# A change to a kernel

A Trainium2 kernel in raw Bass. Each change is traced through the code before it is run; then its result is given, and at the end why.

## The inputs

The reference program's inputs, by name, type and shape:

~~~text
x: float32 [16, 256, 256]
itok_B_0_6: int32 [16]
L0_cond_down_w: float32 [8, 256, 128]
L0_cond_down_b: float32 [8, 128]
L0_cond_up_w: float32 [8, 128, 256]
L0_cond_up_b: float32 [8, 256]
L0_cond_ln_g: float32 [8, 256]
L0_cond_ln_b: float32 [8, 256]
L0_ffn_gate_w: float32 [256, 8]
L0_ffn_gate_b: float32 [8]
L0_ffn_sh_w1: float32 [256, 1024]
L0_ffn_sh_b1: float32 [1024]
L0_ffn_sh_w2: float32 [1024, 256]
L0_ffn_sh_b2: float32 [256]
L0_ffn_ew1: float32 [8, 256, 1024]
L0_ffn_eb1: float32 [8, 1024]
L0_ffn_ew2: float32 [8, 1024, 256]
L0_ffn_eb2: float32 [8, 256]
~~~

## The kernel

This version passes the check below. Parts that the changes do not touch are left out, as marked.

~~~python
import concourse.bass as bass
from concourse import mybir
from contextlib import ExitStack
F32 = mybir.dt.float32
F16 = mybir.dt.float16
I32 = mybir.dt.int32
U32 = mybir.dt.uint32
ALU = mybir.AluOpType
ACT = mybir.ActivationFunctionType
AX = mybir.AxisListType
ABSMAX = bass.bass_isa.ReduceOp.absmax
B, S, D = 16, 256, 256
NE, I = 8, 1024
P = 128
NT = B * S // P
TS = 256
NX = (2 * B * S - NE) // TS + NE
SLOTS = NX * TS
EXPMASK = 0x7F800000
TINY = 1e-30
GR = 16
class Lane:
    def __init__(self, sem):
        self.sem, self.done, self.queue, self.passed = sem, 0, [], {}
    def wait(self, *tokens):
        for token in tokens:
            if token is None:
                continue
            sem, value = token
            if self.passed.get(id(sem), 0) < value:
                self.passed[id(sem)] = value
                self.queue.append(lambda eng, s=sem, v=value: eng.wait_ge(s, v))
    def do(self, make):
        self.done += 1
        self.queue.append(lambda eng, s=self.sem: make(eng).then_inc(s, 1))
        return (self.sem, self.done)
    def more(self, make):
        self.queue.append(lambda eng: make(eng))
    def dma(self, slot, make):
        slot[1] += 16
        self.queue.append(lambda eng, s=slot[0]: make(eng).then_inc(s, 16))
        return (slot[0], slot[1])
    def play(self, eng):
        for step in self.queue:
            step(eng)
def adaln_moe(nc, x, ids, wpack, vecs, gnb, gate_w, gate_b, w1, w2, b1, b2, out):
    ctx = ExitStack()
    with ctx:
        def sb(name, shape, dt):
            return ctx.enter_context(nc.sbuf_tensor(name, shape, dt))
        def sem(name):
            return ctx.enter_context(nc.semaphore(name))
        def slot(name):
            return [sem(name), 0]
        xs_d = nc.dram_tensor("xs_sorted", (SLOTS, D), F32, kind="Internal").ap()
        ys_d = nc.dram_tensor("ys_sorted", (SLOTS, D), F32, kind="Internal").ap()
        ws_d = nc.dram_tensor("w_split", (NE, 2, P, 2 * 2048), F16, kind="Internal").ap()
        prm_d = nc.dram_tensor("prm", (NE, P, 16), F32, kind="Internal").ap()
        pe, act, dve, pool, sp = (Lane(sem(n)) for n in ("pe_n", "act_n", "dve_n", "pool_n", "sp_n"))
        acc = sb("acc", [P, NT, D], F32)
        xl = sb("xl", [P, NT, D], F32)
        xTh = sb("xTh", [P, B, 2 * TS], F16)
        xTl = sb("xTl", [P, B, 2 * TS], F16)
        wsh = sb("wsh", [P, 2, 2, 2048], F16)
        wreg = sb("wreg", [P, 8192], F32)
        stage01 = sb("stage01", [P, 2, 2048], F32)
        ereg = sb("ereg", [P, 4096], F32)
        hf = sb("hf", [P, 4, 512], F32)
        hh = sb("hh", [P, 2, 2048], F16)
        hl = sb("hl", [P, 2, 2048], F16)
        b2s = sb("b2s", [P, D], F32)
        prm = sb("prm_t", [P, 3, 16], F32)
        prms = sb("prms", [P, 16], F32)
        prmw = sb("prmw", [P, 2, 16], F32)
        ident = sb("ident", [P, P], F32)
        tri = sb("tri", [P, P], F32)
        ones = sb("ones", [P, P], F32)
        gw = sb("gw", [P, 2, NE], F32)
        gb = sb("gb", [P, NE], F32)
        gnb_t = sb("gnb_t", [P, 32], F32)
        b1t = sb("b1t", [P, NE + 1, 8], F32)
        mxs = sb("mxs", [P, NE + 3], F32)
        mxa = sb("mxa", [P, NE + 3], F32)
        sm = sb("sm", [P, 24], F32)
        idt = sb("idt", [1, B], I32)
        etab = sb("etab", [1, NX + 1], I32)
        st = sb("st", [P, 3, 2, 6], F32)
        mv = sb("mv", [P, 3, 2, 2], F32)
        rs = sb("rs", [P, 3, 5, 2], F32)
        wt = sb("wt", [P, 2, NT], F32)
        pos = sb("pos", [P, 2, NT], I32)
        stage = [stage01[:, 0, :], stage01[:, 1, :], ereg[:, 0:2048], ereg[:, 2048:4096]]
        xg = ereg[:, 0:1024].rearrange("p (s j d) -> p s j d", s=2, j=2)
        xgh = ereg[:, 1024:1536].bitcast(F16).rearrange("p (s n) -> p s n", s=2)
        xgl = ereg[:, 1536:2048].bitcast(F16).rearrange("p (s n) -> p s n", s=2)
        yo = ereg[:, 2048:3072].rearrange("p (s j d) -> p s j d", s=2, j=2)
        b2t = ereg[:, 3072:3840].rearrange("p (s d) -> p s d", s=3)
        def views(at, width, n):
            return [wreg[:, a:a + width] for a in range(at, at + n * width, width)]
        wpk = views(0, 513, 3)
        xT = views(1540, 512, 2)
        zT = views(2564, 256, 2)
        yb = views(3076, 512, 3)
        xlT = views(4612, 512, 2)
        vec = wreg[0:1, 5636:5636 + 9 * D].rearrange("p (s n) -> p s n", s=3)
        rt = views(0, 256, 3)
        we = wreg[:, :].bitcast(F16).rearrange("p (s m h n) -> p s m h n", s=2, m=2, h=2)
        hv = hf[:, :, :].rearrange("p a b -> p (a b)")
        yg = xl[:, :, :].rearrange("p (r two) d -> p r two d", two=2)
        H = [ctx.enter_context(nc.psum_tensor(f"H{i}", [P, 512], F32)) for i in range(4)]
        Y = [ctx.enter_context(nc.psum_tensor(f"Y{i}", [P, 512], F32)) for i in range(2)]
        T = [ctx.enter_context(nc.psum_tensor(f"T{i}", [P, 512], F32)) for i in range(2)]
        PG = H[3]
        d_small, d_ids, d_zero, d_sc = slot("d_small"), slot("d_ids"), slot("d_zero"), slot("d_sc")
        d_x = [slot(f"d_x{i}") for i in range(B)]
        d_wp = [slot(f"d_wp{i}") for i in range(3)]
        d_st = [slot(f"d_st{i}") for i in range(4)]
        d_ws = [slot(f"d_ws{i}") for i in range(6)]
        d_pw = [slot(f"d_pw{i}") for i in range(2)]
        d_w1 = [slot(f"d_w1{i}") for i in range(2)]
        d_w2 = [slot(f"d_w2{i}") for i in range(2)]
        d_xg = [slot(f"d_xg{i}") for i in range(2)]
        d_pr = [slot(f"d_pr{i}") for i in range(3)]
        d_ys = [slot(f"d_ys{i}") for i in range(2)]
        d_g = [slot(f"d_g{i}") for i in range(GR)]
        d_out = slot("d_out")
        t_zero = dve.do(lambda e: e.memset(xl[:, 24:32, :], 0.0))
        dve.do(lambda e: e.memset(prmw[:, :, :], 0.0))
        zrows = xl[:, 24:32, :].rearrange("p a n -> p (a n)")
        xs_v = xs_d.rearrange("(p a) d -> p (a d)", p=P)
        n0 = SLOTS * D // P
        clears = list(range(0, n0, 2048))
        t_xs0 = [None]
        def clear_rows():
            if clears:
                a = clears.pop(0)
                n = min(2048, n0 - a)
                act.wait(t_zero)
                t_xs0[0] = act.dma(d_zero, lambda e: e.dma_start(xs_v[:, a:a + n], zrows[:, 0:n]))
        t_ids = sp.dma(d_ids, lambda e: e.dma_start(idt[:, :], ids.rearrange("(a b) -> a b", a=1)))
        t_x = [None] * B
        def load_x(b):
            t_x[b] = sp.dma(d_x[b], lambda e: e.dma_start(
                acc[:, 2 * b:2 * b + 2, :], x[b].rearrange("(j p) d -> p j d", p=P)))
        t_wp = [None] * B
        free_wp = [(), (), ()]
        def load_tables(b):
            sp.wait(*free_wp[b % 3])
            def both(e):
                r = e.value_load(idt[0:1, b:b + 1], min_val=0, max_val=NE - 1)
                e.dma_start(wpk[b % 3], wpack[bass.ds(r, 1), :, :].rearrange("a p n -> p (a n)"))\
                 .then_inc(d_wp[b % 3][0], 16)
                return e.dma_start(vec[0:1, b % 3, :], vecs[bass.ds(r, 1), :])
            d_wp[b % 3][1] += 16
            t_wp[b] = sp.dma(d_wp[b % 3], both)
        t_stage = {}
        free_stage = [(), (), (), ()]
        units = [(NE, 0), (NE, 1)] + [(e, m) for e in range(NE) for m in range(2)]
        def load_stage(u):
            ex, m = units[u]
            sp.wait(*free_stage[u % 4])
            src = w1[ex].rearrange("(k p) n -> p k n", p=P) if m == 0 else w2[ex].rearrange("(k p) n -> p k n", p=P)
            dst = stage[u % 4].rearrange("p (k n) -> p k n", k=2 if m == 0 else 8)
            t_stage[u] = sp.dma(d_st[u % 4], lambda e: e.dma_start(dst, src))
        load_x(0)
        sp.wait(t_ids)
        load_tables(0)
        for dst, src in ((gnb_t[:, :], gnb.rearrange("t e (a c) -> (t e a) c", c=32)),
                         (b1t[:, :, :], b1.rearrange("e (c p) -> p e c", p=P)),
                         (gw[:, :, :], gate_w.rearrange("(k p) e -> p k e", p=P)),
                         (gb[:, :], gate_b.rearrange("(a e) -> a e", a=1).broadcast_to([P, NE])),
                         (b2s[:, :], b2[NE:NE + 1, :].broadcast_to([P, D]))):
            t_small = sp.dma(d_small, lambda e, d=dst, s=src: e.dma_start(d, s, allow_slow_non_contiguous=True))
        load_x(1)
        load_tables(1)
        load_tables(2)
        load_stage(0)
        for b in range(2, 6):
            load_x(b)
        for u in range(1, 4):
            load_stage(u)
        t_m = pool.do(lambda e: e.memset(ident[:, :], 0.0))
        t_m = pool.do(lambda e: e.memset(ones[:, :], 1.0))
        pool.wait(t_m)
        t_id = pool.do(lambda e: e.affine_select(out=ident[:, :], in_=ident[:, :], compare_op=ALU.not_equal,
                                                 fill=1.0, base=0, pattern=[[-1, P]], channel_multiplier=1))
        t_tri = pool.do(lambda e: e.affine_select(out=tri[:, :], in_=ones[:, :], compare_op=ALU.is_gt,
                                                  fill=0.0, base=0, pattern=[[1, P]], channel_multiplier=-1))
        XS, XI, XM = sm[:, 0:1], sm[:, 1:2], sm[:, 2:3]
        HI_, TMP, WI, HB = sm[:, 3:4], sm[:, 4:5], sm[:, 5:6], sm[:, 6:7]
        def d1(make):
            t = dve.do(make)
            dve.wait(t)
            return t
        def pow2(src, inverse, scale):
            d1(lambda e: e.tensor_scalar(TMP.bitcast(I32), src.bitcast(I32), EXPMASK, None, ALU.bitwise_and))
            d1(lambda e: e.tensor_scalar(inverse, TMP, TINY, 2.0 ** -14, ALU.max, ALU.mult))
            return d1(lambda e: e.reciprocal(scale, inverse))
        dve.wait(t_small)
        dve.do(lambda e: e.tensor_reduce(mxs[:, 0:NE + 1], b1t[:, :, :], AX.X, ALU.max, apply_absolute_value=True))
        dve.do(lambda e: e.memset(mxs[:, NE + 1:NE + 3], 0.0))
# ... lines 202 to 204 left out
        t_mxs = dve.do(lambda e: e.tensor_reduce(mxs[64:128, NE + 2:NE + 3], gnb_t[64:128, :], AX.X, ALU.max,
                                                 apply_absolute_value=True))
        pool.wait(t_mxs)
        t_mxa = pool.do(lambda e: e.partition_all_reduce(mxa[:, :], mxs[:, :], P, ABSMAX))
        dve.wait(t_mxa)
        d1(lambda e: e.tensor_scalar(XM, mxa[:, NE + 1:NE + 2], 16.0, mxa[:, NE + 2:NE + 3], ALU.mult, ALU.add))
        XN = sm[:, 7:8]
# ... lines 212 to 216 left out
        def unit_max(u):
            part = sm[:, 8 + u % 2:9 + u % 2]
            if units[u][1] == 0:
                dve.wait(t_stage[u])
                t = dve.do(lambda e: e.tensor_reduce(part, stage[u % 4], AX.X, ALU.max, apply_absolute_value=True))
            else:
                unit_out_free(u)
                act.wait(t_stage[u])
                t = act.do(lambda e: e.activation(unit_dst(u)[:, 0, :], stage[u % 4], ACT.Abs, accum_out=part))
            pool.wait(t)
            t_bound[u] = pool.do(lambda e: e.partition_all_reduce(sm[:, 10 + u % 2:11 + u % 2], part, P, ABSMAX))
        U1 = 6
        def unit_out_free(u):
            if u >= U1:
                act.wait(*phase1_over)
            if u >= U1 + 4:
                act.wait(t_store[u - 4])
            elif 4 <= u < U1:
                act.wait(t_store[u - 2])
        def unit_dst(u):
            ex, m = units[u]
            if ex == NE:
                return wsh[:, m, :, :]
            if u < U1:
                return (hh, hl)[u % 2][:, :, :]
            return we[:, u % 4 // 2, u % 2, :, :]
        def unit_prm(u):
            ex, _ = units[u]
            return prms if ex == NE else prmw[:, ex % 2, :]
# ... lines 246 to 262 left out
        def unit_high(u):
            hi = unit_dst(u)[:, 0, :]
            unit_out_free(u)
            act.wait(t_scale[u], t_stage[u])
            t_high[u] = act.do(lambda e: e.activation(hi, stage[u % 4], ACT.Copy, scale=sm[:, 12 + u % 2:13 + u % 2]))
        def unit_low(u):
            hi, lo = unit_dst(u)[:, 0, :], unit_dst(u)[:, 1, :]
            dve.wait(t_high[u])
            t_lo[u] = dve.do(lambda e: e.scalar_tensor_tensor(lo, stage[u % 4], sm[:, 12 + u % 2:13 + u % 2], hi,
                                                              ALU.mult, ALU.subtract))
            free_stage[u % 4] = (t_lo[u],)
            if u + 4 < len(units):
                load_stage(u + 4)
            if u >= 2:
                unit_store(u)
        t_store, t_pwst, t_bound, t_scale, t_high = {}, {}, {}, {}, {}
        def unit_store(u):
            ex, m = units[u]
            sp.wait(t_lo[u])
            t_store[u] = sp.dma(d_ws[4 + u % 2 if u < U1 else u % 4], lambda e: e.dma_start(
                ws_d[ex, m, :, :], unit_dst(u).rearrange("p h n -> p (h n)")))
            if m == 1:
                sp.wait(t_prmw[ex])
                t_pwst[ex] = sp.dma(d_pw[ex % 2], lambda e: e.dma_start(prm_d[ex, :, :], prmw[:, ex % 2, :]))
        def v3(n, w=NE):
            return hv[:, n * 256:n * 256 + NT * w].rearrange("p (i e) -> p i e", e=w)
        L, MX, IX, M1, M2, MM, EX, SC = (v3(n) for n in range(8))
        r_iota = sb("r_iota", [P, NE], F32)
        r_iotat = sb("r_iotat", [1, NX], F32)
        i_t = sb("i_t", [P, NX], I32)
        ixf = sb("ixf", [P, NT, 2], F32)
        rw = sb("rw", [P, 4, NT], F32)
        ce = sb("ce", [P, 6, NE], F32)
        ci = sb("ci", [P, 2, NE], I32)
        posf = sb("posf", [P, 2, NT], F32)
        ge = sb("ge", [1, NX, NE], F32)
        ef = sb("ef", [1, 2, NX], F32)
        t = pool.do(lambda e: e.iota(i_t[:, :], pattern=[[1, NX]], base=0, channel_multiplier=0))
        dve.wait(t)
        d1(lambda e: e.tensor_copy(r_iota[:, :], i_t[:, 0:NE]))
        d1(lambda e: e.tensor_copy(r_iotat[:, :], i_t[0:1, :]))
        def bc(ap, shape):
            return ap.broadcast_to(shape)
        tk = {}
        def before(name, b):
            return None if b < 0 else tk[name, b]
        def p1_transpose(b):
            pe.wait(t_x[b], t_id)
            pe.wait(before("xT", b - 1))
            for j in range(2):
                for k in range(2):
                    f = pe.do if (j, k) == (1, 1) else pe.more
                    t = f(lambda e, j=j, k=k: e.transpose(T[0][:, k * 256 + j * P:k * 256 + (j + 1) * P],
                                                          acc[:, 2 * b + j, k * P:(k + 1) * P], ident[:, :]))
            tk["tx", b] = t
            act.wait(t, before("z", b - 2))
            tk["xT", b] = act.do(lambda e: e.activation(xT[b % 2], T[0][:, :], ACT.Copy))
        def p1_down(b):
            pe.wait(t_wp[b], tk["xT", b], before("zT", b - 1))
            for k in range(2):
                f = pe.do if k else pe.more
                t = f(lambda e, k=k: e.matmul(H[0][:, 0:256], wpk[b % 3][:, k * P:(k + 1) * P],
                                              xT[b % 2][:, k * 256:(k + 1) * 256], start=k == 0, stop=k == 1))
            tk["z", b] = t
            act.wait(t, before("yp", b - 2))
            tk["zT", b] = act.do(lambda e: e.activation(zT[b % 2], H[0][:, 0:256], ACT.Relu,
                                                        bias=wpk[b % 3][:, 512:513]))
        def p1_up(b):
            pe.wait(tk["zT", b], before("y", b - 2), t_id)
            for j in range(2):
                o = Y[b % 2][:, j * D:(j + 1) * D]
                pe.more(lambda e, j=j, o=o: e.matmul(o, zT[b % 2][:, j * P:(j + 1) * P], wpk[b % 3][:, 256:512],
                                                     start=True, stop=False))
                f = pe.do if j else pe.more
                t = f(lambda e, o=o: e.matmul(o, ones[0:1, :], vec[0:1, b % 3, 0:D], start=False, stop=True))
            tk["yp", b] = t
            dve.wait(t, before("xl", b - 3), t_x[b])
            tk["y", b] = d1(lambda e: e.tensor_tensor(
                yb[b % 3], Y[b % 2][:, :], acc[:, 2 * b:2 * b + 2, :].rearrange("p j d -> p (j d)"), ALU.add))
            pool.wait(tk["y", b], tk["tx", b], t_small)
            tk["b2s", b] = pool.do(lambda e: e.tensor_tensor(
                acc[:, 2 * b:2 * b + 2, :], acc[:, 2 * b:2 * b + 2, :],
                b2s[:, :].unsqueeze(1).broadcast_to([P, 2, D]), ALU.add))
            for j in range(2):
                t = dve.do(lambda e, j=j: e.bn_stats(st[:, b % 3, j, :], yb[b % 3][:, j * D:(j + 1) * D]))
            dve.wait(t)
            for j in range(2):
                t = dve.do(lambda e, j=j: e.bn_aggr(mv[:, b % 3, j, :], st[:, b % 3, j, :]))
            dve.wait(t)
            r = rs[:, b % 3, :, :]
            tk["var", b] = dve.do(lambda e: e.tensor_scalar(r[:, 0, :], mv[:, b % 3, :, 1], 1e-5, None, ALU.add))
        def p1_gain(b):
            pe.wait(t_wp[b], t_id, before("xl", b - 2))
            tk["gb", b] = pe.do(lambda e: e.matmul(H[1 + b % 2][:, :], ones[0:1, :], vec[0:1, b % 3, D:3 * D],
                                                   start=True, stop=True))
            free_wp[b % 3] = (tk["yp", b], tk["gb", b], tk["zT", b])
        def p1_sqrt(b):
            r = rs[:, b % 3, :, :]
            act.wait(tk["var", b])
            tk["sd", b] = act.do(lambda e: e.activation(r[:, 1, :], r[:, 0, :], ACT.Sqrt))
        def p1_norm(b):
            r = rs[:, b % 3, :, :]
            dve.wait(tk["sd", b])
            d1(lambda e: e.reciprocal(r[:, 2, :], r[:, 1, :]))
            d1(lambda e: e.tensor_tensor(r[:, 3, :], r[:, 2, :], r[:, 2, :], ALU.mult))
            d1(lambda e: e.tensor_tensor(r[:, 3, :], r[:, 3, :], r[:, 0, :], ALU.mult))
            d1(lambda e: e.tensor_scalar(r[:, 3, :], r[:, 3, :], -0.5, 1.5, ALU.mult, ALU.add))
            d1(lambda e: e.tensor_tensor(r[:, 4, :], r[:, 2, :], r[:, 3, :], ALU.mult))
            dve.wait(tk["gb", b], t_xs0[0] if b >= 12 else None)
            for j in range(2):
                t = dve.do(lambda e, j=j: e.scalar_tensor_tensor(
                    yb[b % 3][:, j * D:(j + 1) * D], yb[b % 3][:, j * D:(j + 1) * D], mv[:, b % 3, j, 0:1],
                    H[1 + b % 2][:, 0:D], ALU.subtract, ALU.mult))
            dve.wait(t)
            for j in range(2):
                t = dve.do(lambda e, j=j: e.scalar_tensor_tensor(
                    xl[:, 2 * b + j, :], yb[b % 3][:, j * D:(j + 1) * D], r[:, 4, j:j + 1],
                    H[1 + b % 2][:, D:2 * D], ALU.mult, ALU.add))
            tk["xl", b] = t
            pool.wait(t, tk["b2s", b])
            tk["acc", b] = pool.do(lambda e: e.tensor_tensor(
                acc[:, 2 * b:2 * b + 2, :], acc[:, 2 * b:2 * b + 2, :], xl[:, 2 * b:2 * b + 2, :], ALU.add))
        def p1_split(b):
            pe.wait(tk["xl", b], before("xlT", b - 1))
            for j in range(2):
                for k in range(2):
                    f = pe.do if (j, k) == (1, 1) else pe.more
                    t = f(lambda e, j=j, k=k: e.transpose(T[1][:, k * 256 + j * P:k * 256 + (j + 1) * P],
                                                          xl[:, 2 * b + j, k * P:(k + 1) * P], ident[:, :]))
            act.wait(t, before("lg", b - 2), before("xlo", b - 2))
            tk["xlT", b] = act.do(lambda e: e.activation(xlT[b % 2], T[1][:, :], ACT.Copy))
        def p1_high(b):
            act.wait(tk["xlT", b], t_xs)
            tk["xhi", b] = act.do(lambda e: e.activation(xTh[:, b, :], xlT[b % 2], ACT.Copy, scale=XS))
        def p1_low(b):
            dve.wait(tk["xhi", b])
            tk["xlo", b] = dve.do(lambda e: e.scalar_tensor_tensor(xTl[:, b, :], xlT[b % 2], XS, xTh[:, b, :],
                                                                   ALU.mult, ALU.subtract))
        def p1_logits(b):
            pe.wait(tk["xlT", b], t_small, before("L", b - 1))
            for j in range(2):
                for k in range(2):
                    f = pe.do if (j, k) == (1, 1) else pe.more
                    i = 2 * b + j
                    t = f(lambda e, i=i, j=j, k=k: e.matmul(
                        PG[:, i * NE:(i + 1) * NE], xlT[b % 2][:, k * 256 + j * P:k * 256 + (j + 1) * P],
                        gw[:, k, :], start=k == 0, stop=k == 1))
            tk["lg", b] = t
        def at(s, lag, *stages):
            if 0 <= s - lag < B:
                for stage_ in stages:
                    stage_(s - lag)
        def p1_top(b):
            dve.wait(tk["lg", b], t_small)
            tk["L", b] = d1(lambda e: e.tensor_tensor(
                L[:, 2 * b:2 * b + 2, :], PG[:, 2 * b * NE:(2 * b + 2) * NE].rearrange("p (i e) -> p i e", e=NE),
                bc(gb[:, :].unsqueeze(1), [P, 2, NE]), ALU.add))
            for i in (2 * b, 2 * b + 1):
                t = dve.do(lambda e, i=i: e.max(MX[:, i, :], L[:, i, :]))
            dve.wait(t)
            for i in (2 * b, 2 * b + 1):
                t = dve.do(lambda e, i=i: e.max_index(IX[:, i, :].bitcast(U32), MX[:, i, :], L[:, i, :]))
            tk["top", b] = t
        for s in range(B + 8):
            at(s, 7, p1_top)
            at(s, 4, p1_norm)
            at(s, 5, p1_split)
            at(s, 2, p1_up)
            at(s, 1, p1_down)
            at(s, 5, p1_high)
            if s + 6 < B:
                load_x(s + 6)
            at(s, 0, p1_transpose)
            at(s, 3, p1_gain)
            if 3 <= s < B:
                load_tables(s)
            at(s, 6, p1_logits)
            at(s, 2, p1_sqrt)
            at(s, 5, p1_low)
            if s >= 4:
                clear_rows()
            u, odd = divmod(s - 2, 2)
            if odd and 0 <= u < U1:
                unit_scale(u)
                unit_high(u)
            if not odd:
                if 0 <= u - 1 < U1:
                    unit_low(u - 1)
                if 0 <= u < U1:
                    unit_max(u)
        phase1_over += [(l.sem, l.done) for l in (pe, act, pool, dve)]
        NS = 9
        tiles = [("s", b) for b in range(NS)] + [("e", t) for t in range(NX)] + [("s", b) for b in range(NS, B)]
        first_e, last_e = NS, NS + NX - 1
        K = {}
        def prior(name, k, *c):
            if k < 0 or (name in ("t", "xs", "ys") and tiles[k][0] == "s"):
                return None
            return K[(name, k) + c]
        hh_free = (t_store[U1 - 2], t_store[U1 - 1])
        def operands(k):
            kind, n = tiles[k]
            if kind == "s":
                W = [[wsh[:, m, h, :] for h in range(2)] for m in range(2)]
                return xTh[:, n, :], xTl[:, n, :], W, prms, (tk["xlo", n], t_lo[0], t_lo[1], t_prmw[NE])
            W = [[we[:, k % 2, m, h, :] for h in range(2)] for m in range(2)]
            return xgh[:, k % 2, :], xgl[:, k % 2, :], W, prm[:, k % 3, :], (K["xs", k], K["w1", k])
        def gemm1(k):
            xh, xlo, W, _, ready = operands(k)
            pe.wait(*ready)
            for c in range(4):
                pe.wait(prior("a", k - 1, c), *((t_L,) if k == 0 and c == 3 else ()))
                for half in range(2):
                    col = (2 * c + half) * P
# ... lines 477 to 484 left out
        def activate(k, between):
            kind, n = tiles[k]
            _, _, _, pr, ready = operands(k)
            for c in range(4):
                act.wait(K["h", k, c], prior("lo", k - 1, c), *((K["p", k],) if kind == "e" else ready),
                         *((t_route,) if k == 0 else ()))
                for half in range(2):
# ... lines 492 to 498 left out
                if kind == "s" and c % 2:
                    act.wait(ta, *free)
                    t = act.do(lambda e, c=c, dst=dst: e.activation(hh[:, k % 2, dst], hf[:, c, :], ACT.Copy,
                                                                    scale=pr[:, 9:10]))
                    dve.wait(*free)
                else:
                    dve.wait(ta, *free)
                    if kind == "e":
                        dve.wait(K["p", k])
                    t = dve.do(lambda e, c=c, dst=dst: e.tensor_scalar(hh[:, k % 2, dst], hf[:, c, :], pr[:, 9:10],
                                                                       None, ALU.mult))
                dve.wait(t)
                K["lo", k, c] = dve.do(lambda e, c=c, dst=dst: e.scalar_tensor_tensor(
                    hl[:, k % 2, dst], hf[:, c, :], pr[:, 9:10], hh[:, k % 2, dst], ALU.mult, ALU.subtract))
                between(4 * k + c)
        shp = [P, NT, NE]
        t_L = tk["L", B - 1]
        dve.wait(tk["top", B - 1])
        d1(lambda e: e.tensor_copy(ixf[:, :, :], IX[:, :, 0:2].bitcast(U32)))
        for q, M in enumerate((M1, M2)):
            t = dve.do(lambda e, q=q, M=M: e.tensor_tensor(M, bc(ixf[:, :, q:q + 1], shp),
                                                           bc(r_iota[:, :].unsqueeze(1), shp), ALU.is_equal))
        dve.wait(t)
        t_M = d1(lambda e: e.tensor_tensor(MM, M1, M2, ALU.add))
        gemm1(0)
        pe.wait(t_M, t_tri)
        MMf = hv[:, 5 * 256:6 * 256]
        pe.more(lambda e: e.matmul(T[0][:, 0:256], tri[:, :], MMf, start=True, stop=True))
        t_rank = pe.do(lambda e: e.matmul(T[0][:, 256:512], ones[:, :], MMf, start=True, stop=True))
        d1(lambda e: e.tensor_tensor(SC, L, bc(MX[:, :, 0:1], shp), ALU.subtract))
        t = d1(lambda e: e.tensor_tensor(rw[:, 0, :].unsqueeze(2), MX[:, :, 1:2], MX[:, :, 0:1], ALU.subtract))
        act.wait(t)
        t = act.do(lambda e: e.activation(EX, SC, ACT.Exp))
# ... lines 532 to 534 left out
        TOT = rt[2].rearrange("p (i e) -> p i e", e=NE)
# ... lines 536 to 545 left out
        for h in (1, 2, 4):
            dve.do(lambda e, a=a, c=c, h=h: e.tensor_tensor(ce[:, c, h:], ce[:, a, h:], ce[:, a, :NE - h], ALU.add))
            d1(lambda e, a=a, c=c, h=h: e.tensor_copy(ce[:, c, :h], ce[:, a, :h]))
            a, c = c, (c + 1 if a == 0 else (2 if c == 1 else 3))
        cum = ce[:, a, :]
        d1(lambda e: e.tensor_tensor(ce[:, 4, :], cum, ce[:, 0, :], ALU.subtract))
        d1(lambda e: e.tensor_scalar(ce[:, 5, :], ce[:, 4, :], float(TS), None, ALU.mult))
        d1(lambda e: e.tensor_tensor(A, A, TOT, ALU.subtract))
        d1(lambda e: e.tensor_tensor(A, A, bc(ce[:, 5, :].unsqueeze(1), shp), ALU.add))
        d1(lambda e: e.tensor_tensor(A, A, T[0][:, 0:256].rearrange("p (i e) -> p i e", e=NE), ALU.add))
        for q, M in enumerate((M1, M2)):
            d1(lambda e, M=M: e.tensor_tensor(M, M, A, ALU.mult))
            d1(lambda e, q=q, M=M: e.reduce_sum(posf[:, q, :], M, AX.X))
        t_pos = d1(lambda e: e.tensor_copy(pos[:, :, :], posf[:, :, :]))
        sh2 = [1, NX, NE]
        d1(lambda e: e.tensor_tensor(ge[:, :, :], bc(r_iotat[:, :].unsqueeze(2), sh2),
                                     bc(cum[0:1, :].unsqueeze(1), sh2), ALU.is_ge))
        d1(lambda e: e.reduce_sum(ef[:, 0, :], ge[:, :, :], AX.X))
        d1(lambda e: e.tensor_scalar(ef[:, 1, :], ef[:, 0, :], float(NE - 1), None, ALU.min))
        t_etab = d1(lambda e: e.tensor_copy(etab[:, 0:NX], ef[:, 1, :]))
        dve.wait(t_ex)
        d1(lambda e: e.reduce_sum(rw[:, 2, :], EX, AX.X))
        d1(lambda e: e.reciprocal(rw[:, 2, :], rw[:, 2, :]))
        d1(lambda e: e.tensor_tensor(rw[:, 1, :], rw[:, 1, :], rw[:, 2, :], ALU.mult))
        d1(lambda e: e.tensor_tensor(rw[:, 3, :], rw[:, 2, :], rw[:, 1, :], ALU.add))
        d1(lambda e: e.tensor_scalar(rw[:, 3, :], rw[:, 3, :], 1e-9, None, ALU.add))
        d1(lambda e: e.reciprocal(rw[:, 3, :], rw[:, 3, :]))
        d1(lambda e: e.tensor_tensor(wt[:, 0, :], rw[:, 2, :], rw[:, 3, :], ALU.mult))
        t_route = d1(lambda e: e.tensor_tensor(wt[:, 1, :], rw[:, 1, :], rw[:, 3, :], ALU.mult))
        phase1_over += [t_route, t_rank]
        assert not clears
        assert not clears
        pool.wait(t_pos, t_xs0[0], *[(l.sem, l.done) for l in (pool,)])
        pool_scatter = []
        for i in range(NT):
# ... lines 581 to 584 left out
        def scatter(n):
            for _ in range(n):
                if pool_scatter:
                    i, q = pool_scatter.pop(0)
                    t_sc[0] = pool.dma(d_sc, lambda e, i=i, q=q: e.indirect_dma_start(
                        xs_d, bass.IndirectOffsetOnAxis(pos[:, q, i:i + 1], 0), xl[:, i, :], None))
        def load_expert(k, what):
# ... lines 592 to 594 left out
            def weights(m, dst, slot_):
                def make(e):
                    r = e.value_load(etab[0:1, n:n + 1], min_val=0, max_val=NE - 1)
                    return e.dma_start(dst, ws_d[bass.ds(r, 1), m, :, :].rearrange("a p n -> p (a n)"))
                return sp.dma(slot_, make)
            sp.wait(t_etab, *t_store.values(), *t_pwst.values())
            if what == "w1":
                sp.wait(prior("g1", k - 2))
                K["w1", k] = weights(0, we[:, k % 2, 0, :, :].rearrange("p h n -> p (h n)"), d_w1[k % 2])
            elif what == "w2":
                sp.wait(prior("g2", k - 2))
                K["w2", k] = weights(1, we[:, k % 2, 1, :, :].rearrange("p h n -> p (h n)"), d_w2[k % 2])
            elif what == "x":
                sp.wait(prior("t", k - 2), t_sc[0])
                K["x", k] = sp.dma(d_xg[k % 2], lambda e: e.dma_start(
                    xg[:, k % 2, :, :], xs_d[n * TS:(n + 1) * TS, :].rearrange("(j p) d -> p j d", p=P)))
            else:
                sp.wait(prior("ev", k - 3))
                d_pr[k % 3][1] += 16
                def make(e):
                    r = e.value_load(etab[0:1, n:n + 1], min_val=0, max_val=NE - 1)
                    e.dma_start(prm[:, k % 3, :], prm_d[bass.ds(r, 1), :, :].rearrange("a p n -> p (a n)"))\
                     .then_inc(d_pr[k % 3][0], 16)
                    return e.dma_start(b2t[:, k % 3, :], b2[bass.ds(r, 1), :].broadcast_to([P, D]))
                K["p", k] = sp.dma(d_pr[k % 3], make)
        def turn(k):
            if tiles[k][0] != "e":
                return
            pe.wait(K["x", k], prior("xs", k - 2), *(T_free if k < first_e + 2 else ()))
            for j in range(2):
                for q in range(2):
# ... lines 626 to 635 left out
        def gemm2(k):
            kind, n = tiles[k]
            _, _, W, pr, _ = operands(k)
            pe.wait(K["lo", k, 3], prior("ev", k - 2))
            if kind == "e":
                pe.wait(K["w2", k])
            for j in range(2):
                for ch in range(8):
# ... lines 644 to 653 left out
            if kind == "s":
                dve.wait(tk["acc", n])
                a = acc[:, 2 * n:2 * n + 2, :].rearrange("p j d -> p (j d)")
                K["ev", k] = dve.do(lambda e: e.scalar_tensor_tensor(a, Y[k % 2][:, :], pr[:, 10:11], a,
# ... lines 658 to 663 left out
        def store_rows(k):
            n = tiles[k][1]
            sp.wait(K["ev", k])
            K["ys", k] = sp.dma(d_ys[k % 2], lambda e: e.dma_start(
                ys_d[n * TS:(n + 1) * TS, :].rearrange("(j p) d -> p j d", p=P), yo[:, k % 2, :, :]))
# ... lines 669 to 682 left out
        G = {}
        def gather(i):
            r = i % GR
            pool.wait(K["ys", last_e], K["ys", last_e - 1], G.get(("o", i - GR)), t_sc[0])
            for q in range(2):
                G["g", i] = pool.dma(d_g[r], lambda e, q=q: e.indirect_dma_start(
                    yg[:, r, q, :], None, ys_d, bass.IndirectOffsetOnAxis(pos[:, q, i:i + 1], 0)))
        def finish(i):
            r = i % GR
            dve.wait(G["g", i], K["ev", sh_of[i // 2]], t_route)
            d1(lambda e: e.scalar_tensor_tensor(acc[:, i, :], yg[:, r, 0, :], wt[:, 0, i:i + 1], acc[:, i, :],
                                                ALU.mult, ALU.add))
            t = d1(lambda e: e.scalar_tensor_tensor(acc[:, i, :], yg[:, r, 1, :], wt[:, 1, i:i + 1], acc[:, i, :],
                                                    ALU.mult, ALU.add))
            G["o", i] = t
            sp.wait(t)
            G["out"] = sp.dma(d_out, lambda e: e.dma_start(
                out[i // 2, (i % 2) * P:(i % 2 + 1) * P, :], acc[:, i, :]))
# ... lines 701 to 734 left out
        for i in range(NT):
            if ("g", i) not in G:
                gather(i)
            if ("o", i) not in G:
                finish(i)
        sp.wait(G["out"])
        block = ctx.enter_context(nc.Block())
        block.sync(sp.play)
# ... lines 743 to 746 left out
def kernel(**inputs):
# ... lines 748 to 767 left out
    for name, a in lay.items():
        arrays[f"in_{name}"] = np.ascontiguousarray(a)
        args.append(nc.dram_tensor(f"in_{name}", a.shape, mybir.dt.from_np(a.dtype), kind="ExternalInput").ap())
    args.append(nc.dram_tensor("out_y", (B, S, D), F32, kind="ExternalOutput").ap())
# ... lines 772 to 775 left out
~~~

## The check

Each version is built for the chip and then run in the instruction-level simulator with its race detector on. The run must end, and the outputs must be finite and agree with the reference within bounds. A version can fail by a data race, a semaphore race, a deadlock, NaN or inf, wrong values, a read of memory that it has not written, or a refusal by the build. The simulator fills memory that was never written with NaN and refuses most reads of bytes that still belong to an earlier tile. The race detector takes semaphore waits and drains, with what follows from them, as order. Queue order serves between TensorE's matmuls and transposes, except in the row-tile case below; on another engine it does not order a compute instruction's write after an earlier compute instruction's read, whatever the distance. It also counts as data races, when nothing orders them, two engines on one PSUM bank and 32-partition quadrant, reads included; two matmuls from different row tiles of one tiling mode into one bank and quadrant; and two Pool instructions in which different Q7 cores both read or both write the same 16 partitions, the cores being counted from each operand's start partition. A wait on an engine's compute instruction covers its earlier compute instructions. Most reads of SBUF or PSUM bytes last written under another tensor's name are refused, padding included.

## Change 1, to the kernel above

~~~diff
--- before.py
+++ after.py
@@ -72,6 +72,7 @@
         prm = sb("prm_t", [P, 3, 16], F32)
         prms = sb("prms", [P, 16], F32)
         prmw = sb("prmw", [P, 2, 16], F32)
+        zT = sb("zT", [P, 2, D], F32)
         ident = sb("ident", [P, P], F32)
         tri = sb("tri", [P, P], F32)
         ones = sb("ones", [P, P], F32)
@@ -99,11 +100,12 @@
             return [wreg[:, a:a + width] for a in range(at, at + n * width, width)]
         wpk = views(0, 513, 3)
         xT = views(1540, 512, 2)
-        zT = views(2564, 256, 2)
-        yb = views(3076, 512, 3)
-        xlT = views(4612, 512, 2)
-        vec = wreg[0:1, 5636:5636 + 9 * D].rearrange("p (s n) -> p s n", s=3)
+        yb = views(2564, 512, 3)
+        xlT = wreg[:, 4100:4612]
+        row = views(4612, 3 * D, 2)
+        vec = views(6148, 2 * D, 3)
         rt = views(0, 256, 3)
+        small = views(768, 1024, 1)[0]
         we = wreg[:, :].bitcast(F16).rearrange("p (s m h n) -> p s m h n", s=2, m=2, h=2)
         hv = hf[:, :, :].rearrange("p a b -> p (a b)")
         yg = xl[:, :, :].rearrange("p (r two) d -> p r two d", two=2)
@@ -114,6 +116,7 @@
         d_small, d_ids, d_zero, d_sc = slot("d_small"), slot("d_ids"), slot("d_zero"), slot("d_sc")
         d_x = [slot(f"d_x{i}") for i in range(B)]
         d_wp = [slot(f"d_wp{i}") for i in range(3)]
+        d_row = [slot(f"d_row{i}") for i in range(2)]
         d_st = [slot(f"d_st{i}") for i in range(4)]
         d_ws = [slot(f"d_ws{i}") for i in range(6)]
         d_pw = [slot(f"d_pw{i}") for i in range(2)]
@@ -142,17 +145,20 @@
         def load_x(b):
             t_x[b] = sp.dma(d_x[b], lambda e: e.dma_start(
                 acc[:, 2 * b:2 * b + 2, :], x[b].rearrange("(j p) d -> p j d", p=P)))
-        t_wp = [None] * B
-        free_wp = [(), (), ()]
-        def load_tables(b):
-            sp.wait(*free_wp[b % 3])
-            def both(e):
+        t_wp, t_row = [None] * B, [None] * B
+        free_wp, free_row = [None] * 3, [None] * 2
+        def load_adapter(b):
+            sp.wait(free_wp[b % 3])
+            def make(e):
                 r = e.value_load(idt[0:1, b:b + 1], min_val=0, max_val=NE - 1)
-                e.dma_start(wpk[b % 3], wpack[bass.ds(r, 1), :, :].rearrange("a p n -> p (a n)"))\
-                 .then_inc(d_wp[b % 3][0], 16)
-                return e.dma_start(vec[0:1, b % 3, :], vecs[bass.ds(r, 1), :])
-            d_wp[b % 3][1] += 16
-            t_wp[b] = sp.dma(d_wp[b % 3], both)
+                return e.dma_start(wpk[b % 3], wpack[bass.ds(r, 1), :, :].rearrange("a p n -> p (a n)"))
+            t_wp[b] = sp.dma(d_wp[b % 3], make)
+        def load_row(b):
+            sp.wait(free_row[b % 2])
+            def make(e):
+                r = e.value_load(idt[0:1, b:b + 1], min_val=0, max_val=NE - 1)
+                return e.dma_start(row[b % 2][0:1, :], vecs[bass.ds(r, 1), :])
+            t_row[b] = sp.dma(d_row[b % 2], make)
         t_stage = {}
         free_stage = [(), (), (), ()]
         units = [(NE, 0), (NE, 1)] + [(e, m) for e in range(NE) for m in range(2)]
@@ -164,7 +170,8 @@
             t_stage[u] = sp.dma(d_st[u % 4], lambda e: e.dma_start(dst, src))
         load_x(0)
         sp.wait(t_ids)
-        load_tables(0)
+        load_adapter(0)
+        load_row(0)
         for dst, src in ((gnb_t[:, :], gnb.rearrange("t e (a c) -> (t e a) c", c=32)),
                          (b1t[:, :, :], b1.rearrange("e (c p) -> p e c", p=P)),
                          (gw[:, :, :], gate_w.rearrange("(k p) e -> p k e", p=P)),
@@ -172,8 +179,9 @@
                          (b2s[:, :], b2[NE:NE + 1, :].broadcast_to([P, D]))):
             t_small = sp.dma(d_small, lambda e, d=dst, s=src: e.dma_start(d, s, allow_slow_non_contiguous=True))
         load_x(1)
-        load_tables(1)
-        load_tables(2)
+        load_adapter(1)
+        load_row(1)
+        load_adapter(2)
         load_stage(0)
         for b in range(2, 6):
             load_x(b)
@@ -288,19 +296,27 @@
             return hv[:, n * 256:n * 256 + NT * w].rearrange("p (i e) -> p i e", e=w)
         L, MX, IX, M1, M2, MM, EX, SC = (v3(n) for n in range(8))
         r_iota = sb("r_iota", [P, NE], F32)
-        r_iotat = sb("r_iotat", [1, NX], F32)
         i_t = sb("i_t", [P, NX], I32)
-        ixf = sb("ixf", [P, NT, 2], F32)
-        rw = sb("rw", [P, 4, NT], F32)
-        ce = sb("ce", [P, 6, NE], F32)
-        ci = sb("ci", [P, 2, NE], I32)
-        posf = sb("posf", [P, 2, NT], F32)
-        ge = sb("ge", [1, NX, NE], F32)
-        ef = sb("ef", [1, 2, NX], F32)
+        carve = [0]
+        def scratch(*shape, parts=P, dt=F32):
+            n = 1
+            for d_ in shape:
+                n *= d_
+            a = small[0:parts, carve[0]:carve[0] + n]
+            carve[0] += n
+            a = a if dt == F32 else a.bitcast(dt)
+            return a if len(shape) == 1 else a.rearrange("p (a b) -> p a b", b=shape[1])
+        r_iotat = scratch(NX, parts=1)
+        ixf = scratch(NT, 2)
+        rw = scratch(4, NT)
+        ce = scratch(6, NE)
+        ci = scratch(2, NE, dt=I32)
+        posf = scratch(2, NT)
+        ge = scratch(NX, NE, parts=1)
+        ef = scratch(2, NX, parts=1)
         t = pool.do(lambda e: e.iota(i_t[:, :], pattern=[[1, NX]], base=0, channel_multiplier=0))
         dve.wait(t)
         d1(lambda e: e.tensor_copy(r_iota[:, :], i_t[:, 0:NE]))
-        d1(lambda e: e.tensor_copy(r_iotat[:, :], i_t[0:1, :]))
         def bc(ap, shape):
             return ap.broadcast_to(shape)
         tk = {}
@@ -325,24 +341,18 @@
                                               xT[b % 2][:, k * 256:(k + 1) * 256], start=k == 0, stop=k == 1))
             tk["z", b] = t
             act.wait(t, before("yp", b - 2))
-            tk["zT", b] = act.do(lambda e: e.activation(zT[b % 2], H[0][:, 0:256], ACT.Relu,
+            tk["zT", b] = act.do(lambda e: e.activation(zT[:, b % 2, :], H[0][:, 0:256], ACT.Relu,
                                                         bias=wpk[b % 3][:, 512:513]))
         def p1_up(b):
             pe.wait(tk["zT", b], before("y", b - 2), t_id)
             for j in range(2):
                 o = Y[b % 2][:, j * D:(j + 1) * D]
-                pe.more(lambda e, j=j, o=o: e.matmul(o, zT[b % 2][:, j * P:(j + 1) * P], wpk[b % 3][:, 256:512],
-                                                     start=True, stop=False))
                 f = pe.do if j else pe.more
-                t = f(lambda e, o=o: e.matmul(o, ones[0:1, :], vec[0:1, b % 3, 0:D], start=False, stop=True))
-            tk["yp", b] = t
-            dve.wait(t, before("xl", b - 3), t_x[b])
-            tk["y", b] = d1(lambda e: e.tensor_tensor(
-                yb[b % 3], Y[b % 2][:, :], acc[:, 2 * b:2 * b + 2, :].rearrange("p j d -> p (j d)"), ALU.add))
-            pool.wait(tk["y", b], tk["tx", b], t_small)
-            tk["b2s", b] = pool.do(lambda e: e.tensor_tensor(
-                acc[:, 2 * b:2 * b + 2, :], acc[:, 2 * b:2 * b + 2, :],
-                b2s[:, :].unsqueeze(1).broadcast_to([P, 2, D]), ALU.add))
+                t = f(lambda e, j=j, o=o: e.matmul(o, zT[:, b % 2, j * P:(j + 1) * P], wpk[b % 3][:, 256:512],
+                                                   start=True, stop=True))
+            tk["yp", b] = free_wp[b % 3] = t
+            dve.wait(t, tk["xb", b])
+            tk["y", b] = d1(lambda e: e.tensor_tensor(yb[b % 3], Y[b % 2][:, :], yb[b % 3], ALU.add))
             for j in range(2):
                 t = dve.do(lambda e, j=j: e.bn_stats(st[:, b % 3, j, :], yb[b % 3][:, j * D:(j + 1) * D]))
             dve.wait(t)
@@ -351,11 +361,18 @@
             dve.wait(t)
             r = rs[:, b % 3, :, :]
             tk["var", b] = dve.do(lambda e: e.tensor_scalar(r[:, 0, :], mv[:, b % 3, :, 1], 1e-5, None, ALU.add))
-        def p1_gain(b):
-            pe.wait(t_wp[b], t_id, before("xl", b - 2))
-            tk["gb", b] = pe.do(lambda e: e.matmul(H[1 + b % 2][:, :], ones[0:1, :], vec[0:1, b % 3, D:3 * D],
-                                                   start=True, stop=True))
-            free_wp[b % 3] = (tk["yp", b], tk["gb", b], tk["zT", b])
+        def p1_tables(b):
+            pool.wait(t_row[b], before("xl", b - 3), t_x[b], t_small)
+            tk["vec", b] = pool.do(lambda e: e.partition_broadcast(vec[b % 3], row[b % 2][0:1, D:3 * D]))
+            t = pool.do(lambda e: e.partition_broadcast(row[b % 2][:, 0:D], row[b % 2][0:1, 0:D]))
+            pool.wait(t)
+            a = acc[:, 2 * b:2 * b + 2, :]
+            tk["xb", b] = free_row[b % 2] = pool.do(lambda e: e.tensor_tensor(
+                yb[b % 3].rearrange("p (j d) -> p j d", j=2), a,
+                row[b % 2][:, 0:D].unsqueeze(1).broadcast_to([P, 2, D]), ALU.add))
+            pool.wait(tk["tx", b])
+            tk["b2s", b] = pool.do(lambda e: e.tensor_tensor(
+                a, a, b2s[:, :].unsqueeze(1).broadcast_to([P, 2, D]), ALU.add))
         def p1_sqrt(b):
             r = rs[:, b % 3, :, :]
             act.wait(tk["var", b])
@@ -368,16 +385,16 @@
             d1(lambda e: e.tensor_tensor(r[:, 3, :], r[:, 3, :], r[:, 0, :], ALU.mult))
             d1(lambda e: e.tensor_scalar(r[:, 3, :], r[:, 3, :], -0.5, 1.5, ALU.mult, ALU.add))
             d1(lambda e: e.tensor_tensor(r[:, 4, :], r[:, 2, :], r[:, 3, :], ALU.mult))
-            dve.wait(tk["gb", b], t_xs0[0] if b >= 12 else None)
+            dve.wait(tk["vec", b], t_xs0[0] if b >= 12 else None)
             for j in range(2):
                 t = dve.do(lambda e, j=j: e.scalar_tensor_tensor(
                     yb[b % 3][:, j * D:(j + 1) * D], yb[b % 3][:, j * D:(j + 1) * D], mv[:, b % 3, j, 0:1],
-                    H[1 + b % 2][:, 0:D], ALU.subtract, ALU.mult))
+                    vec[b % 3][:, 0:D], ALU.subtract, ALU.mult))
             dve.wait(t)
             for j in range(2):
                 t = dve.do(lambda e, j=j: e.scalar_tensor_tensor(
                     xl[:, 2 * b + j, :], yb[b % 3][:, j * D:(j + 1) * D], r[:, 4, j:j + 1],
-                    H[1 + b % 2][:, D:2 * D], ALU.mult, ALU.add))
+                    vec[b % 3][:, D:2 * D], ALU.mult, ALU.add))
             tk["xl", b] = t
             pool.wait(t, tk["b2s", b])
             tk["acc", b] = pool.do(lambda e: e.tensor_tensor(
@@ -389,14 +406,14 @@
                     f = pe.do if (j, k) == (1, 1) else pe.more
                     t = f(lambda e, j=j, k=k: e.transpose(T[1][:, k * 256 + j * P:k * 256 + (j + 1) * P],
                                                           xl[:, 2 * b + j, k * P:(k + 1) * P], ident[:, :]))
-            act.wait(t, before("lg", b - 2), before("xlo", b - 2))
-            tk["xlT", b] = act.do(lambda e: e.activation(xlT[b % 2], T[1][:, :], ACT.Copy))
+            act.wait(t, before("lg", b - 1), before("xlo", b - 1))
+            tk["xlT", b] = act.do(lambda e: e.activation(xlT, T[1][:, :], ACT.Copy))
         def p1_high(b):
             act.wait(tk["xlT", b], t_xs)
-            tk["xhi", b] = act.do(lambda e: e.activation(xTh[:, b, :], xlT[b % 2], ACT.Copy, scale=XS))
+            tk["xhi", b] = act.do(lambda e: e.activation(xTh[:, b, :], xlT, ACT.Copy, scale=XS))
         def p1_low(b):
             dve.wait(tk["xhi", b])
-            tk["xlo", b] = dve.do(lambda e: e.scalar_tensor_tensor(xTl[:, b, :], xlT[b % 2], XS, xTh[:, b, :],
+            tk["xlo", b] = dve.do(lambda e: e.scalar_tensor_tensor(xTl[:, b, :], xlT, XS, xTh[:, b, :],
                                                                    ALU.mult, ALU.subtract))
         def p1_logits(b):
             pe.wait(tk["xlT", b], t_small, before("L", b - 1))
@@ -405,7 +422,7 @@
                     f = pe.do if (j, k) == (1, 1) else pe.more
                     i = 2 * b + j
                     t = f(lambda e, i=i, j=j, k=k: e.matmul(
-                        PG[:, i * NE:(i + 1) * NE], xlT[b % 2][:, k * 256 + j * P:k * 256 + (j + 1) * P],
+                        PG[:, i * NE:(i + 1) * NE], xlT[:, k * 256 + j * P:k * 256 + (j + 1) * P],
                         gw[:, k, :], start=k == 0, stop=k == 1))
             tk["lg", b] = t
         def at(s, lag, *stages):
@@ -425,18 +442,20 @@
             tk["top", b] = t
         for s in range(B + 8):
             at(s, 7, p1_top)
+            at(s, 6, p1_logits)
             at(s, 4, p1_norm)
             at(s, 5, p1_split)
             at(s, 2, p1_up)
+            at(s, 1, p1_tables)
             at(s, 1, p1_down)
             at(s, 5, p1_high)
             if s + 6 < B:
                 load_x(s + 6)
             at(s, 0, p1_transpose)
-            at(s, 3, p1_gain)
-            if 3 <= s < B:
-                load_tables(s)
-            at(s, 6, p1_logits)
+            if 3 <= s + 1 < B and s >= 2:
+                load_adapter(s + 1)
+            if 1 <= s < B - 1:
+                load_row(s + 1)
             at(s, 2, p1_sqrt)
             at(s, 5, p1_low)
             if s >= 4:
@@ -513,6 +532,7 @@
                 between(4 * k + c)
         shp = [P, NT, NE]
         t_L = tk["L", B - 1]
+        d1(lambda e: e.tensor_copy(r_iotat, i_t[0:1, :]))
         dve.wait(tk["top", B - 1])
         d1(lambda e: e.tensor_copy(ixf[:, :, :], IX[:, :, 0:2].bitcast(U32)))
         for q, M in enumerate((M1, M2)):
@@ -558,7 +578,7 @@
             d1(lambda e, q=q, M=M: e.reduce_sum(posf[:, q, :], M, AX.X))
         t_pos = d1(lambda e: e.tensor_copy(pos[:, :, :], posf[:, :, :]))
         sh2 = [1, NX, NE]
-        d1(lambda e: e.tensor_tensor(ge[:, :, :], bc(r_iotat[:, :].unsqueeze(2), sh2),
+        d1(lambda e: e.tensor_tensor(ge[:, :, :], bc(r_iotat.unsqueeze(2), sh2),
                                      bc(cum[0:1, :].unsqueeze(1), sh2), ALU.is_ge))
         d1(lambda e: e.reduce_sum(ef[:, 0, :], ge[:, :, :], AX.X))
         d1(lambda e: e.tensor_scalar(ef[:, 1, :], ef[:, 0, :], float(NE - 1), None, ALU.min))
~~~

### Trace

1. Hunks, in order.
   - `zT` becomes its own SBUF tensor `[P, 2, D]`.
   - `wreg` views move: `yb`, a single `xlT`, `row` (2 slots), `vec` (3 slots on all partitions), `small`.
   - `d_row` semaphores are added (2).
   - `load_tables` splits into `load_adapter` (`d_wp`, +16) and `load_row` (`d_row`, +16); the start-up calls follow.
   - Routing scratch (`r_iotat`, `ixf`, `rw`, `ce`, `ci`, `posf`, `ge`, `ef`) is carved from `small`.
   - `p1_down` and `p1_up` use the new `zT`; the bias matmul and the Pool `b2s` add leave `p1_up`.
   - `p1_gain` (PE, `H[1]`/`H[2]`) becomes `p1_tables` (Pool broadcasts, `xb`, `b2s`).
   - `p1_norm` reads `vec` in SBUF.
   - `xlT` is single; its waits use lag 1.
   - The loop order changes; the `r_iotat` copy moves after the loop.

2. Layout of `wreg` (8192 floats). `wpk` 0..1539, `xT` 1540..2564, `yb` 2564..4100, `xlT` 4100..4612, `row` 4612..6148, `vec` 6148..7684. Nothing live in phase 1 overlaps, and the end lies below 8192. `rt` is 0..768 and `small` 768..1792, which are disjoint.

3. Does the scratch fit? NX = 8184 // 256 + 8 = 39. Sizes: 39 + 64 + 128 + 48 + 16 + 64 + 312 + 78 = 749, under 1024. The occupied range is 768..1517, so it lies over `wpk[1]` and `wpk[2]` only. SBUF loses 2996 bytes of scratch and gains 2048 for `zT`, so space is not a concern.

4. Is anything still using `wpk` when DVE writes `r_iotat`? That copy follows the loop, where `p1_top(15)` ran `dve.wait(tk["lg", 15])`. PE's `lg(15)` at s = 21 comes after `yp(15)` at s = 17, and `p1_up` waited on ACT's `zT`, which reads the bias column. Every `t_wp` was waited on by `p1_down`. The start is ordered. At the end, ACT writes `we` for u >= 6 only after `phase1_over`, which gains `t_route`; the printed scratch users precede `t_route` on DVE with waits. Some users are left out and not judged. All of it carries the one name `wreg`, and each printed scratch piece is written before its printed read.

5. `load_adapter`. At s = 2 it loads b = 3 into slot 0 and waits on `free_wp[0]`, set to `yp(0)` by `p1_up(0)` earlier in the same trip. At s = 8 it loads b = 9, waiting on `yp(6)`. The last is s = 14, b = 15, waiting on `yp(12)`. `yp` comes after both down matmuls and after the `zT` wait, so all readers of the slot are covered. Semaphore counts 16, 32, and so on never have two transfers in flight, because `p1_down` waited on the former `t_wp`.

6. `load_row`. At s = 1 it loads b = 2 and waits on `free_row[0]` = `xb(0)`, set by `p1_tables(0)` in the same trip; the last is s = 14, b = 15, waiting on `xb(13)`. `xb` follows both broadcasts, and a wait on it covers them. The DMA rewriting `row[0:1, :]` is therefore ordered after the readers and after the broadcast that writes `row[:, 0:D]`.

7. `xlT` with one slot. ACT writes `xlT(b)` at s = b + 5 after `before("lg", b - 1)` and `before("xlo", b - 1)`. `p1_logits(b - 1)` now stands before `p1_split(b)` in that trip, and `p1_low(b - 1)` ran at s = b + 4, so both tokens exist. ACT's own earlier read in `xhi(b - 1)` is covered because `xlo` waited on `xhi`. For a cycle: logits(b) needs L(b - 1), and `p1_top(b - 1)` is traced first at s = b + 6. No cycle appears.

8. `p1_tables`, first part. For b = 3 at s = 4, Pool waits `t_row[3]`, `xl(0)` (from `p1_norm(0)`, earlier in the trip), `t_x[3]` and `t_small`. `vec[0]` and `yb[0]` were last read by DVE's final `scalar_tensor_tensor` of b = 0, which `xl(0)` covers. The two broadcasts touch disjoint columns: the first reads 256..768 of `row`, the second reads and writes 0..256, and both outputs start at partition 0. The second rewrites partition 0 with its own value. `pool.wait(t)` then orders both before `xb` reads the broadcast row. All operands lie in SBUF, so the Trainium skill's PSUM rule for GpSimd is respected. The skill does not say anything about this broadcast instruction in place.

9. `p1_tables`, second part. `xb` is a Pool `tensor_tensor` that writes `yb[b % 3]` and reads `a = acc[:, 2 * b:2 * b + 2, :]`. After it comes `pool.wait(tk["tx", b])`, and then `b2s` writes the same `a`. Does anything order that write after `xb`'s read?
   - `tk["tx", b]` is a PE token for the transposes at s = b. PE waited only for `t_x[b]`, `t_id` and `xT(b - 1)`; none of these depends on `xb(b)`.
   - The preceding `pool.wait(t)` concerns the broadcast before `xb`, not `xb`.
   - `xb`'s own token is stored in `tk["xb", b]` and `free_row[b % 2]`. It is waited on by DVE in `p1_up` and by SP in `load_row`, never by Pool before `b2s`.
   
   For b = 0: `xb(0)` reads `acc[:, 0:2, :]` and `b2s(0)` writes `acc[:, 0:2, :]` with only PE's semaphore waited on between them. The check's rule is that queue order on an engine other than PE does not order a write after an earlier read. The GPSIMD page of the Trainium skill also says that an instruction's completion does not hold back the next Pool instruction. So the pair is unordered for all 16 values of b.

10. Was the pair ordered in the old code? There DVE read `acc` for `y`, and Pool ran `pool.wait(tk["y", b], tk["tx", b], t_small)` before `b2s`. The wait on `y` covered the read. Moving the read to Pool dropped that wait, and no replacement took its place.

11. Remaining places. DVE's `y` waits on `xb(b)`, traced at s = b + 1 before `p1_up` at b + 2, then rewrites `yb` in place under one instruction. `p1_norm` waits on `vec(b)`, a Pool token from s = b + 1. `acc(b)` on Pool waits on `b2s(b)` and `xl(b)`. `b2s` is also ordered after PE's reads by `tx`. `zT`'s slot waits on `yp(b - 2)`, and the Y bank waits on `y(b - 2)`. The single up matmul with `start=True, stop=True` is complete, and its bias arrives through `xb`, so the values agree.

12. Weighing. Layout, loads, scratch and the single `xlT` close. The open pair is Pool's read of `acc` in `xb` against Pool's write in `b2s`, present from the first sample on every schedule. Each core handles its own partitions, so the values may come out right, but the detector needs a wait or drain here. The forecast is a data race on `acc`, met first at b = 0.

Verdict before the run: it fails with a data race (chance of passing: 6 in 100).

### Result

The version passed the check.

## Why change 1 passed

A near version failed with a data race:

~~~text
RaceCondition: Single-core race (core 0)
WRITE(wreg) without proper synchronization with prior op READ(wreg) which is PE instruction #29, but this WRITE is only synchronized with PE instructions through #20. The current op is SDMA packets on HWDGE queue of SP (qSPDynamicHW) engines 0,1,2,3,4,5,6,7,8,9,10,11,12,13,14,15 (#27 on engine 0).
Prior Instruction I-6821 :  PE Matmult wait:S[act_n]>=8 out=[dt.float32@H0_set:[[512, 128], [1, 256]]] in=[dt.float32@wreg_set+2052:[[8192, 128], [1, 256]], dt.float32@wreg_set:[[8192, 128], [1, 128]]] start_tensor_calc=True stop_tensor_calc=False tile_size=(128, 128) tile_position=(0, 0) 
[cut]
~~~

From that version to this one (the hunks that bear on the fault; 12 others are left out):

~~~diff
--- before.py
+++ after.py
@@ -143,15 +146,18 @@
             t_x[b] = sp.dma(d_x[b], lambda e: e.dma_start(
                 acc[:, 2 * b:2 * b + 2, :], x[b].rearrange("(j p) d -> p j d", p=P)))
-        t_wp = [None] * B
-        free_wp = [(), (), ()]
-        def load_tables(b):
-            sp.wait(*free_wp[b % 3])
-            def both(e):
+        t_wp, t_row = [None] * B, [None] * B
+        free_wp, free_row = [None] * 3, [None] * 2
+        def load_adapter(b):
+            sp.wait(free_wp[b % 3])
+            def make(e):
                 r = e.value_load(idt[0:1, b:b + 1], min_val=0, max_val=NE - 1)
-                e.dma_start(wpk[b % 3], wpack[bass.ds(r, 1), :, :].rearrange("a p n -> p (a n)"))\
-                 .then_inc(d_wp[b % 3][0], 16)
-                return e.dma_start(vec[b % 3][0:1, :], vecs[bass.ds(r, 1), :])
-            d_wp[b % 3][1] += 16
-            t_wp[b] = sp.dma(d_wp[b % 3], both)
+                return e.dma_start(wpk[b % 3], wpack[bass.ds(r, 1), :, :].rearrange("a p n -> p (a n)"))
+            t_wp[b] = sp.dma(d_wp[b % 3], make)
+        def load_row(b):
+            sp.wait(free_row[b % 2])
+            def make(e):
+                r = e.value_load(idt[0:1, b:b + 1], min_val=0, max_val=NE - 1)
+                return e.dma_start(row[b % 2][0:1, :], vecs[bass.ds(r, 1), :])
+            t_row[b] = sp.dma(d_row[b % 2], make)
         t_stage = {}
         free_stage = [(), (), (), ()]
@@ -333,7 +349,7 @@
                 o = Y[b % 2][:, j * D:(j + 1) * D]
                 f = pe.do if j else pe.more
-                t = f(lambda e, j=j, o=o: e.matmul(o, zT[b % 2][:, j * P:(j + 1) * P], wpk[b % 3][:, 256:512],
+                t = f(lambda e, j=j, o=o: e.matmul(o, zT[:, b % 2, j * P:(j + 1) * P], wpk[b % 3][:, 256:512],
                                                    start=True, stop=True))
-            tk["yp", b] = t
+            tk["yp", b] = free_wp[b % 3] = t
             dve.wait(t, tk["xb", b])
             tk["y", b] = d1(lambda e: e.tensor_tensor(yb[b % 3], Y[b % 2][:, :], yb[b % 3], ALU.add))
@@ -347,11 +363,12 @@
             tk["var", b] = dve.do(lambda e: e.tensor_scalar(r[:, 0, :], mv[:, b % 3, :, 1], 1e-5, None, ALU.add))
         def p1_tables(b):
-            pool.wait(t_wp[b], before("xl", b - 3))
-            tk["vec", b] = pool.do(lambda e: e.partition_broadcast(vec[b % 3], vec[b % 3][0:1, :]))
-            pool.wait(tk["vec", b], t_x[b], t_small)
+            pool.wait(t_row[b], before("xl", b - 3), t_x[b], t_small)
+            tk["vec", b] = pool.do(lambda e: e.partition_broadcast(vec[b % 3], row[b % 2][0:1, D:3 * D]))
+            t = pool.do(lambda e: e.partition_broadcast(row[b % 2][:, 0:D], row[b % 2][0:1, 0:D]))
+            pool.wait(t)
             a = acc[:, 2 * b:2 * b + 2, :]
-            tk["xb", b] = pool.do(lambda e: e.tensor_tensor(
+            tk["xb", b] = free_row[b % 2] = pool.do(lambda e: e.tensor_tensor(
                 yb[b % 3].rearrange("p (j d) -> p j d", j=2), a,
-                vec[b % 3][:, 0:D].unsqueeze(1).broadcast_to([P, 2, D]), ALU.add))
+                row[b % 2][:, 0:D].unsqueeze(1).broadcast_to([P, 2, D]), ALU.add))
             pool.wait(tk["tx", b])
             tk["b2s", b] = pool.do(lambda e: e.tensor_tensor(
@@ -373,12 +390,11 @@
                 t = dve.do(lambda e, j=j: e.scalar_tensor_tensor(
                     yb[b % 3][:, j * D:(j + 1) * D], yb[b % 3][:, j * D:(j + 1) * D], mv[:, b % 3, j, 0:1],
-                    vec[b % 3][:, D:2 * D], ALU.subtract, ALU.mult))
+                    vec[b % 3][:, 0:D], ALU.subtract, ALU.mult))
             dve.wait(t)
             for j in range(2):
                 t = dve.do(lambda e, j=j: e.scalar_tensor_tensor(
                     xl[:, 2 * b + j, :], yb[b % 3][:, j * D:(j + 1) * D], r[:, 4, j:j + 1],
-                    vec[b % 3][:, 2 * D:3 * D], ALU.mult, ALU.add))
+                    vec[b % 3][:, D:2 * D], ALU.mult, ALU.add))
             tk["xl", b] = t
-            free_wp[b % 3] = (tk["yp", b], tk["zT", b], t)
             pool.wait(t, tk["b2s", b])
             tk["acc", b] = pool.do(lambda e: e.tensor_tensor(
@@ -436,7 +453,8 @@
                 load_x(s + 6)
             at(s, 0, p1_transpose)
-            if 4 <= s < B + 1:
-                load_tables(s - 1)
-            at(s, 6, p1_logits)
+            if 3 <= s + 1 < B and s >= 2:
+                load_adapter(s + 1)
+            if 1 <= s < B - 1:
+                load_row(s + 1)
             at(s, 2, p1_sqrt)
             at(s, 5, p1_low)
~~~

The easiest break is a table load written after its reader. `Lane.wait` skips `None`, so a read traced before its load gets no wait. Here `load_adapter(s + 1)` issues b = 3 at s = 2, and `p1_down(3)` waits on `t_wp[3]` at s = 4. `load_row(s + 1)` likewise precedes `p1_tables` by two trips. The early load is possible because `tk["yp", b] = free_wp[b % 3] = t` frees the adapter at `p1_up`.

The near version called `load_tables(s - 1)` at s = 4, after `p1_down(3)` of the same trip. Counting its PE instructions, #29 is `p1_down(3)`, k = 0: it reads `wreg` at 0 (`wpk[0]`) and at 2052 (`xT[1]`), as in the message. The load waited only for `yp(0)`, `zT(0)` and `xl(0)`; DVE had earlier waited on `yp(1)`, PE #20, which is the message's bound. Both agree.

One pair has no printed wait: `xb` reads `acc`, then `b2s` writes it, both on Pool. The run did not report it. Both start at partition 0, and the GPSIMD page has each core finish its share before starting the next instruction, so its hazard, a different core, is absent. Why the detector accepts the pair is not shown; the check's wording on queue order would reject it.

On a chip. No chip run of this version is shown, and a pass in the simulator leaves that open.

The trace in hindsight. The forecast of a report failed; it rested on step 9: "So the pair is unordered for all 16 values of b." It found correctly that no token stands between `xb` and `b2s`, but cited the GPSIMD page as support. That page warns only of partitions which a different core wrote; step 12 itself noted that each core handles its own partitions and still forecast a data race, which the run did not report. The operands, both `a` from partition 0, showed that the page's hazard was absent. The check's wording on queue order did point to a race, and the run did not report it.

Step 4 said "Every `t_wp` was waited on by `p1_down`" and step 5 began from the load trips, yet neither asked whether the token exists when the wait is traced. `if token is None: continue` makes that the real risk. The numbers in step 5 (b = 3 at s = 2) close it once set beside `p1_down(3)` at s = 4. The sums in steps 2 and 3 recount correctly.

To carry over. When loads move within a software-pipelined trace whose `wait` skips `None`, check that each load is traced before its first reader. For two Pool elementwise instructions, compare start partitions before citing the hazard between different Q7 cores.
